# Adaptive-norm transformer block followed by a rotation from a skew matrix exponential

A Trainium2 kernel in raw Bass, and a series of changes to it. Each change is traced through the code, then its result is given.

Five engine programs run in one block and are ordered only by semaphores; `Links` adds the waits that an engine needs on its own earlier results. The sync and scalar queues load weights and inputs, and setup transposes `wskew` through PSUM banks 0 to 3, computes the modulation and gates, and forms three of the four pieces of the skew entries `v` with `generator_entries`. `paired` then pipelines attention over the samples, from step -2 to step `B + 1`, with unrolled first and last steps around a `Fori` that handles two steps per trip. The tensor engine writes the eight banks, the scalar and vector engines read them out, and the Pool engine does SBUF arithmetic. The attention steps also form the last piece, build the generator, scale it and run the Taylor terms and squarings of its exponential, and a second `paired` loop runs the MLP.

## The inputs

The reference program's inputs, by name, type and shape:

~~~text
x: float32 [16, 128, 144]
cond_1152: float32 [16, 144]
L0_cond_W_qkv: float32 [144, 432]
L0_cond_b_qkv: float32 [432]
L0_cond_W_proj: float32 [144, 144]
L0_cond_b_proj: float32 [144]
L0_cond_W_fc1: float32 [144, 576]
L0_cond_b_fc1: float32 [576]
L0_cond_W_fc2: float32 [576, 144]
L0_cond_b_fc2: float32 [144]
L0_cond_W_ada: float32 [144, 864]
L0_cond_b_ada: float32 [864]
L1_cond_P: float32 [144, 64]
L1_cond_W: float32 [2016, 144]
L1_cond_b: float32 [2016]
~~~

## The kernel

This version passes the check below. Parts that the changes do not touch are left out, as marked.

~~~python
from contextlib import ExitStack
from math import factorial
import concourse.bass as bass
from concourse import mybir
ALU = mybir.AluOpType
ACT = mybir.ActivationFunctionType
AX = mybir.AxisListType
F32 = mybir.dt.float32
BF16 = mybir.dt.bfloat16
I32 = mybir.dt.int32
class Links:
    def __init__(self, eng, sem, apart=None):
        self.eng, self.sem, self.base, self.n, self.apart = eng, sem, 0, 0, apart
    def link(self, ins):
        self.n += 1
        ins.then_inc(self.sem, 1)
        wait(self.eng, self.sem, self.base + self.n, self.apart)
    def mark(self, ins):
        self.n += 1
        ins.then_inc(self.sem, 1)
        return self.n
    def need(self, mark):
        wait(self.eng, self.sem, self.base + mark, self.apart)
    def paired(self, body, per, first, loop_first, loop_last, last):
        for b in range(first, loop_first):
            body(b, b % 2)
        with self.eng.Fori(loop_first // 2, (loop_last + 1) // 2) as i:
            outer_n, outer_base = self.n, self.base
            self.base, self.n = (i - loop_first // 2) * (2 * per) + (outer_base + outer_n), 0
            for parity in range(2):
                body(2 * i + parity, parity)
            assert self.n == 2 * per, self.n
            self.base, self.n = outer_base, outer_n
        self.n += per * (loop_last - loop_first + 1)
        for b in range(loop_last + 1, last + 1):
            body(b, b % 2)
def wait(eng, sem, value, apart=None):
    if isinstance(value, int) and value <= 0:
        return
    eng.wait_ge(sem, value)
    if apart is not None and not isinstance(value, int):
        eng.sem_inc(apart, 1)
def adaln_block_then_rotation(nc, x, cond, W_qkv, b_qkv, W_proj, b_proj, W_fc1, b_fc1, W_fc2, b_fc2,
                              W_ada, b_ada, P, W, bvec, gates_dram, out):
    B, L, C = x.shape
    H = 16
    D = C // H
    FF = W_fc1.shape[1]
    RD = P.shape[1]
    NSK = W.shape[0]
    EPS = 1e-6
    SCALE = float(D) ** -0.5
    C1, C2 = 128, C - 128
    K2 = C2 + 1
    SL = 64
    NP6 = 6 * D
    NC = B // 2
    FK = FF // 128
    FR = FF - 128 * FK
    WP = 126
    WK = NSK // WP
    QB = RD // B
    N_ID, N_ALL, N_FILL = 8, 11, 20
    SQ = 4
    DEG = 12
    THETA = 1.58
    XSQ = 12
    assert B >= DEG + SQ and L == 128 and NSK == RD * (RD - 1) // 2 and WP * WK == NSK and B % 2 == 0
    with ExitStack() as ctx:
        def sb(name, shape, dt=F32):
            return ctx.enter_context(nc.sbuf_tensor(name, shape, dt))
        def sem(name):
            return ctx.enter_context(nc.semaphore(name))
        bank = [ctx.enter_context(nc.psum_tensor(f"bank{i}", [128, 512], F32)) for i in range(8)]
        x_all = sb("x_all", [128, B, C])
        cond_sb = sb("cond_sb", [B, C])
        wada1, wada2 = sb("wada1", [C1, 6 * C]), sb("wada2", [K2, 6 * C])
        wqkv1, wqkv2 = sb("wqkv1", [C1, 3 * C]), sb("wqkv2", [128, 3 * C])
        wfc1a, wfc1b = sb("wfc1a", [C1, FF]), sb("wfc1b", [128, FF])
        wfc2a, wfc2b = sb("wfc2a", [128, FK, C]), sb("wfc2b", [FR + 1, C])
        wproj = sb("wproj", [128, 4, C])
        wskew = sb("wskew", [WP, WK, C])
        wskT1, wskT2 = sb("wskT1", [C1, NSK]), sb("wskT2", [K2, NSK])
        p1, p2 = sb("p1", [C1, 2, RD]), sb("p2", [C2, 2, RD])
        ident = sb("ident", [128, 128])
        identb = sb("identb", [128, 128], BF16)
        eye2 = sb("eye2", [128, RD])
        ones = sb("ones", [128, 32])
        halves = sb("halves", [128, 128])
# ... lines 90 to 97 left out
        mhalf = sb("mhalf", [128, B])
        mtwo = sb("mtwo", [128, 1])
        sumsel = sb("sumsel", [128, 4, 32])
        sumrow = sb("sumrow", [128, 4, 128])
        sil = sb("sil", [B, C])
        sexp = sb("sexp", [B, C])
        sT1, sT2 = sb("sT1", [C1, B]), sb("sT2", [K2, B])
        mod1, mod2 = sb("mod1", [C1, 4, B]), sb("mod2", [C2, 4, B])
        gates_sb = sb("gates_sb", [B, 2 * C])
        gates = sb("gates", [128, B, 2 * C])
        stats = sb("stats", [128, B, 6])
        mv = sb("mv", [128, B, 2])
        rstd = sb("rstd", [128, B])
# ... lines 111 to 116 left out
        QT = [[sb(f"QT{p}{n}", [128, H // 4, 128], BF16) for n in range(2)] for p in range(2)]
        KT = [[sb(f"KT{p}{n}", [128, 2, H // 4, 128], BF16) for n in range(2)] for p in range(2)]
        v144 = sb("v144", [128, C])
        V = [sb(f"V{p}", [128, H, 32]) for p in range(2)]
        nmax = sb("nmax", [128, 2, 8])
        nmr = sb("nmr", [128, 2, 8])
        NM = sb("NM", [128, 2, SL], BF16)
        NMT = sb("NMT", [128, 128], BF16)
        E = sb("E", [128, 4, 4, 128])
        Osb = sb("Osb", [128, 512])
        rsum = sb("rsum", [128, 128])
        ON = sb("ON", [128, 4, 128])
# ... lines 129 to 134 left out
        UT = sb("UT", [128, C])
        U1, U2 = sb("U1", [C1, RD]), sb("U2", [C2, RD])
        ET = sb("ET", [RD, 2, RD])
        PT = sb("PT", [RD, C])
        Z = sb("Z", [128, 3 * RD])
# ... lines 140 to 148 left out
        Dm = sb("Dm", [128, NC, RD])
        Xm = sb("Xm", [128, NC, RD])
        Ym = sb("Ym", [128, NC, RD])
        rowsq = sb("rowsq", [128, NC])
        fro = sb("fro", [128, NC])
        over = sb("over", [128, NC, XSQ])
        limit, halving = sb("limit", [128, XSQ]), sb("halving", [128, XSQ])
        nsc = sb("nsc", [128, NC])
        mstep = sb("mstep", [128, NC])
        flag = sb("flag", [1, 2], I32)
        s_ldc, s_lda, s_ldw, s_ldq, s_ldp, s_ldm, s_ldP = (
            sem(n) for n in ("s_ldc", "s_lda", "s_ldw", "s_ldq", "s_ldp", "s_ldm", "s_ldP"))
        s_ldx = [sem(f"s_ldx{n}") for n in range(4)]
        s_gst, s_gld, s_out = sem("s_gst"), sem("s_gld"), sem("s_out")
        o_dve, o_act, o_pool = sem("o_dve"), sem("o_act"), sem("o_pool")
        s_apart = [sem(f"s_apart{i}") for i in range(4)]
        k_id, k_zero, k_all, k_pad, k_fill, k_more, k_head = (sem(n) for n in ("k_id", "k_zero", "k_all", "k_pad", "k_fill", "k_more", "k_head"))
        s_sil, s_sTp, s_sT, s_adaP, s_mod, s_gsb, s_wTp, s_wTd1, s_wTd2, s_vP, s_v = (
            sem(n) for n in ("s_sil", "s_sTp", "s_sT", "s_adaP", "s_mod", "s_gsb", "s_wTp", "s_wTd1", "s_wTd2", "s_vP", "s_v"))
# ... lines 168 to 185 left out
        def slot(h):
            g, p = h // 2, h % 2
            return g, p, 2 * (g // 4) + p, g % 4
        def head(q, i):
            return 2 * (4 * (q // 2) + i) + q % 2
        def within(b, first, last):
            return not isinstance(b, int) or first <= b <= last
        def normalizing(b):
            return within(b, -2, B - 3)
        def prepares(b):
            return within(b, -1, B - 2)
        def scoring(b):
            return within(b, 0, B - 1)
        def weighing(b):
            return within(b, 1, B)
        def closing(b):
            return within(b, 2, B + 1)
        ATTENTION = (-2, 2, DEG - 1, B + 1)
        MLP = (-2, 4, B - 3, B + 2)
        def only(b, step):
            return isinstance(b, int) and b == step
        def term(b):
            return within(b, 2, DEG)
        def squaring(b):
            return isinstance(b, int) and DEG + 2 <= b < DEG + 2 + SQ
        def parts_of(stack, first, n, step):
            slots = stack[:, :, 0:NP6].rearrange("p h (s d) -> p h s d", d=D)
            return slots[:, :, first:first + (n - 1) * step + 1:step, :]
        PLACES = (((0, 3, 1), (3, 2, 2), (4, 1, 1)), ((2, 3, 1), (0, 2, 5), (1, 1, 1)))
        def heads_of(t, which):
            return t[:, which, :].rearrange("p (h a d) -> p h a d", h=H, a=1)
        block = ctx.enter_context(nc.Block())
        @block.sync
        def _(sp):
            sp.dma_start(cond_sb[:, :], cond).then_inc(s_ldc, 16)
            wv = W.rearrange("(k p) c -> p k c", p=WP)
            for n in range(4):
                sp.dma_start(wskew[:, 4 * n:4 * n + 4, :], wv[:, 4 * n:4 * n + 4, :]).then_inc(s_ldw, 16)
            sp.dma_start(wskT2[C2:K2, :], bvec.rearrange("(a n) -> a n", a=1)).then_inc(s_ldw, 16)
            xv = x.rearrange("b t c -> t b c")
            for n in range(4):
                sp.dma_start(x_all[:, 4 * n:4 * n + 4, :], xv[:, 4 * n:4 * n + 4, :]).then_inc(s_ldx[n], 16)
            sp.dma_start(wfc1a[:, :], W_fc1[0:C1, :]).then_inc(s_ldm, 16)
            sp.wait_ge(k_pad, 2)
            sp.dma_start(wfc1b[0:C2, :], W_fc1[C1:C, :]).then_inc(s_ldm, 16)
            sp.dma_start(wfc1b[C2:K2, :], b_fc1.rearrange("(a n) -> a n", a=1)).then_inc(s_ldm, 16)
            sp.dma_start(wfc2a[:, :, :], W_fc2[0:128 * FK, :].rearrange("(k p) n -> p k n", p=128)).then_inc(s_ldm, 16)
            sp.dma_start(wfc2b[0:FR, :], W_fc2[128 * FK:FF, :]).then_inc(s_ldm, 16)
            sp.dma_start(wfc2b[FR:FR + 1, :], b_fc2.rearrange("(a n) -> a n", a=1)).then_inc(s_ldm, 16)
            sp.wait_ge(k_fill, 1)
            wp = W_proj.rearrange("(a i b d) n -> i a b d n", a=2, i=4, b=2)
            for i in range(4):
                for q in range(4):
                    sp.dma_start(wproj[32 * i:32 * i + D, q, :], wp[i, q // 2, q % 2, :, :]).then_inc(s_ldp, 16)
            sp.dma_start(wproj[D:D + 1, 0, :], b_proj.rearrange("(a n) -> a n", a=1)).then_inc(s_ldp, 16)
            sp.wait_ge(s_gsb, 1)
            sp.dma_start(gates_dram, gates_sb[:, :]).then_inc(s_gst, 16)
            sp.wait_ge(s_gst, 16)
            gd = gates_dram.rearrange("(a b) n -> a (b n)", a=1)
            sp.dma_start(gates[:, :, :].rearrange("p b n -> p (b n)"),
                         gd.to_broadcast([128, B * 2 * C])).then_inc(s_gld, 16)
            def store(b):
                wait(sp, m_out, b + 1)
                sp.dma_start(out[bass.ds(b, 1), :, :].rearrange("a t c -> t (a c)"),
                             x_all[:, bass.ds(b, 1), :].rearrange("p a c -> p (a c)")).then_inc(s_out, 16)
            store(0)
            with sp.Fori(1, B) as b:
                store(b)
            sp.wait_ge(s_out, 16 * B)
        @block.gpsimd
        def _(pool):
# ... lines 257 to 259 left out
            def make(ins, done):
                made[done] = made.get(done, 0) + 1
                ins.then_inc(done, 1)
                pool.wait_ge(done, made[done])
            def diagonal(t, own=slice(0, 128)):
                size = t.shape[1]
                make(nc.gpsimd.affine_select(out=t, in_=zeros[own, 0:size], compare_op=ALU.not_equal, fill=1.0,
                                             base=0, pattern=[[-1, size]], channel_multiplier=1), k_id)
            def below_diagonal(t, own, fill):
                make(nc.gpsimd.affine_select(out=t, in_=zeros[own, 0:RD], compare_op=ALU.is_ge, fill=fill,
                                             base=0, pattern=[[1, RD]], channel_multiplier=-1), k_id)
# ... lines 271 to 295 left out
            def inverse_roots(seen, n, done):
                wait(pool, seen, n, s_apart[0])
                var = mv[:, :, 1:2].rearrange("p b a -> p (b a)")
                link(nc.gpsimd.tensor_scalar(rstd[:, :], var, EPS, None, ALU.add))
                nc.gpsimd.tensor_tensor(rstd[:, :], rstd[:, :], mhalf[:, :], ALU.pow).then_inc(done, 1)
            inverse_roots(s_var1, 1, s_rstd1)
            def rest(b, which, stack):
                wait(pool, s_hi, 2 * b + 1 + which, s_apart[0])
                wait(pool, s_lo, 2 * b, s_apart[0])
                nc.gpsimd.tensor_tensor(heads_of(res, which), heads_of(qk32, which),
                                        parts_of(stack, PLACES[which][0][0], 1, 1), ALU.subtract).then_inc(s_rest, 1)
            def low(b, which, stack):
                wait(pool, s_mid, 2 * b + 1 + which, s_apart[0])
                nc.gpsimd.tensor_tensor(parts_of(stack, *PLACES[which][2]), heads_of(res, which),
                                        parts_of(stack, PLACES[which][1][0], 1, 1), ALU.subtract).then_inc(s_lo, 1)
            def selector(k, n):
                wait(pool, s_Brow, k - 3, s_apart[0])
                nc.gpsimd.tensor_copy(sel[:, n, :], ident[:, bass.ds(k, 1)].to_broadcast([128, 128])).then_inc(s_sel, 1)
            def square_root(k):
                wait(pool, s_Gstep, k + 1, s_apart[0])
                at = bass.ds(k, 1)
                link(nc.gpsimd.tensor_tensor(root[:, at], rec[:, at], mhalf[:, 0:1], ALU.pow))
                nc.gpsimd.tensor_tensor(nroot2[:, at], root[:, at], mtwo[:, :], ALU.mult).then_inc(s_root, 1)
            def masked_column(k):
                wait(pool, s_Bstep, k, s_apart[0])
                nc.gpsimd.tensor_tensor(zm[:, :], Z[:, bass.ds(k + 2 * RD, 1)], negmask[:, bass.ds(k, 1)],
                                        ALU.mult).then_inc(s_zm, 1)
            def coefficient(b):
                nc.gpsimd.tensor_tensor(ckI[:, :], ident[:, :], coef[:, bass.ds(b - 2, 1)].to_broadcast([128, 128]),
                                        ALU.mult).then_inc(s_ck, 1)
            def spread_values(b, parity):
                wait(pool, s_v144, b + 1, s_apart[0])
                wait(pool, s_pv, 4 * b - 4, s_apart[0])
                nc.gpsimd.tensor_copy(V[parity][:, :, 0:D], v144[:, :].rearrange("p (h d) -> p h d", h=H)).then_inc(s_V, 1)
            def added(b):
                wait(pool, s_pr, b + 2, s_apart[0])
                xb = x_all[:, bass.ds(b, 1), :].rearrange("p a c -> p (a c)")
                nc.gpsimd.tensor_tensor(xb, xb, tmp[:, :], ALU.add).then_inc(s_x1, 1)
# ... lines 334 to 360 left out
            link(nc.gpsimd.tensor_scalar(usc[:, 3:4], usc[:, 1:2], 0.0, -2.0, ALU.is_ge, ALU.mult))
            nc.gpsimd.tensor_scalar(usc[:, 0:1], usc[:, 3:4], 1.0, usc[:, 2:3], ALU.add, ALU.mult).then_inc(s_usc, 1)
            inverse_roots(s_var2, 1, s_rstd2)
        @block.scalar
        def _(act):
            lk = Links(act, o_act)
            link = lk.link
            act.dma_start(wada1[:, :], W_ada[0:C1, :]).then_inc(s_lda, 16)
            act.dma_start(wada2[0:C2, :], W_ada[C1:C, :]).then_inc(s_lda, 16)
            act.dma_start(wada2[C2:K2, :], b_ada.rearrange("(a n) -> a n", a=1)).then_inc(s_lda, 16)
            for p in range(2):
                act.dma_start(p1[:, p, :], P[0:C1, :]).then_inc(s_ldP, 16)
                act.dma_start(p2[:, p, :], P[C1:C, :]).then_inc(s_ldP, 16)
            act.dma_start(wqkv1[:, :], W_qkv[0:C1, :]).then_inc(s_ldq, 16)
            act.wait_ge(k_pad, 1)
            act.dma_start(wqkv2[0:C2, :], W_qkv[C1:C, :]).then_inc(s_ldq, 16)
            act.dma_start(wqkv2[C2:K2, :], b_qkv.rearrange("(a n) -> a n", a=1)).then_inc(s_ldq, 16)
            act.wait_ge(s_ldc, 16)
            nc.scalar.activation(sexp[:, :], cond_sb[:, :], ACT.Exp, scale=-1.0).then_inc(s_sil, 1)
            act.wait_ge(k_all, 6)
            nc.scalar.activation(headsel[:, :, :, :].rearrange("p a g t -> p (a g) t"),
                                 hs[:, :, :].rearrange("p a (g t) -> p (a g) t", t=1).to_broadcast([128, 16, 128]),
                                 ACT.Copy).then_inc(k_head, 1)
            for n in range(4):
                wait(act, s_wTp, n + 1)
                nc.scalar.activation(wskT1[:, 504 * n:504 * n + 504], bank[2 * (n % 2)][:, 0:504], ACT.Copy).then_inc(s_wTd1, 1)
            def evacuated(M, bk, seen, n, done):
                act.wait_ge(seen, n)
                nc.scalar.activation(M[:, :, :].rearrange("p c n -> p (c n)"), bank[bk][:, :], ACT.Copy).then_inc(done, 1)
            def generator_entries(first, last):
                for n in range(first, last):
                    wait(act, s_vP, n + 1)
                    nc.scalar.activation(v[:, 1 + 504 * n:505 + 504 * n], bank[5 - 2 * (n % 2)][0:B, 0:504],
                                         ACT.Copy).then_inc(s_v, 1)
            def modulated(b, tp, done, free, freed, row, src):
                wait(act, tp, b + 1)
                wait(act, free, freed)
                for t, m, n in ((hT1[:, :], mod1, C1), (hT2[0:C2, :], mod2, C2)):
                    nc.scalar.activation(t, src[0:n, (0 if n == C1 else 128):(128 if n == C1 else 256)], ACT.Identity,
                                         bias=m[:, row, bass.ds(b, 1)], scale=m[:, row + 1, bass.ds(b, 1)]).then_inc(done, 1)
            def attention(b, parity):
                if weighing(b):
                    act.wait_ge(s_nmT, b)
                    wait(act, s_ST, 4 * b - 4)
                    nc.scalar.activation(NMT[:, :], bank[0][:, 256:320].bitcast(BF16), ACT.Copy).then_inc(s_NMT, 1)
                if prepares(b):
                    wait(act, s_qkv, b + 2)
                    wait(act, s_rest, 2 * b + 2)
                    nc.scalar.activation(qk32[:, 0, :], bank[1][:, 0:C], ACT.Copy, scale=SCALE).then_inc(s_qk32, 1)
                    nc.scalar.activation(qk32[:, 1, :], bank[1][:, C:2 * C], ACT.Copy).then_inc(s_qk32, 1)
                if scoring(b):
                    stacks_transposed(b, parity, 1)
                if prepares(b):
                    wait(act, s_QKp, 2 * b + 2)
                    wait(act, s_qk32, 2 * b + 4)
                    for which, stack in enumerate((qs, ks)):
                        place = PLACES[which][0]
                        nc.scalar.activation(parts_of(stack, *place), heads_of(qk32, which).to_broadcast([128, H, place[1], D]),
                                             ACT.Copy).then_inc(s_hi, 1)
                if only(b, -1):
                    generator_entries(3, 4)
                if closing(b):
                    act.wait_ge(s_pv, 4 * b - 4)
                    nc.scalar.activation(Osb[:, :], bank[5][:, :], ACT.Copy).then_inc(s_O, 1)
                if weighing(b):
                    exponentials(b - 1, 0)
                if prepares(b):
                    for which, stack in enumerate((qs, ks)):
                        place = PLACES[which][1]
                        wait(act, s_rest, 2 * b + 3 + which)
                        nc.scalar.activation(parts_of(stack, *place), heads_of(res, which).to_broadcast([128, H, place[1], D]),
                                             ACT.Copy).then_inc(s_mid, 1)
                if weighing(b):
                    exponentials(b - 1, 1)
                if squaring(b):
                    evacuated(Xm, 0, s_Xp, b - DEG - 1, s_X)
                    evacuated(Ym, 2, s_Xp, b - DEG - 1, s_Y)
                if prepares(b):
                    wait(act, s_V, b + 1)
                    nc.scalar.activation(v144[:, :], bank[1][:, 2 * C:3 * C], ACT.Copy).then_inc(s_v144, 1)
                    stacks_transposed(b + 1, 1 - parity, 0)
                if term(b):
# ... lines 443 to 451 left out
            def exponentials(b, q):
                act.wait_ge(s_ST, 4 * b + q + 1)
                wait(act, s_sums, b)
                nc.scalar.activation(E[:, q, :, :].rearrange("p i t -> p (i t)"), bank[4][:, :],
                                     ACT.Exp).then_inc(s_E, 1)
            def stacks_transposed(b, parity, n):
                wait(act, s_QKp, 2 * b + n + 1)
                wait(act, s_ST, 4 * b - 6 + 2 * n)
                nc.scalar.activation(QT[parity][n][:, :, :].rearrange("p g t -> p (g t)"),
                                     bank[2][:, 0:256].bitcast(BF16), ACT.Copy).then_inc(s_QKT, 1)
                for p in range(2):
                    own = slice(64 * p, 64 * p + 64)
                    nc.scalar.activation(KT[parity][n][own, p, :, :].rearrange("p g t -> p (g t)"),
                                         bank[2][own, 256:512].bitcast(BF16), ACT.Copy).then_inc(s_QKT, 1)
            act.wait_ge(s_mod, 4)
            act.wait_ge(k_all, N_ALL)
            act.wait_ge(k_fill, N_FILL)
            generator_entries(0, 3)
            lk.paired(attention, 0, *ATTENTION)
            def gelu(b, parity):
                wait(act, m_fc1, b + 1)
                wait(act, m_fc2, b - 1)
                nc.scalar.activation(gT[parity][:, 0:FK, :].rearrange("p k t -> p (k t)"), bank[1][:, :],
                                     ACT.Gelu_apprx_tanh).then_inc(m_gT, 1)
                nc.scalar.activation(gT[parity][0:FR, FK, :], bank[2][0:FR, 0:128], ACT.Gelu_apprx_tanh).then_inc(m_gT, 1)
            def mlp(b, parity):
                if within(b, 0, B - 1):
                    gelu(b, parity)
                if within(b, -1, B - 2):
                    modulated(b + 1, m_xnT, m_hT, m_fc1, b + 1, 2, bank[0])
            lk.paired(mlp, 0, *MLP)
        @block.vector
        def _(dve):
            lk = Links(dve, o_dve)
            link = lk.link
            TT, TS, STT = nc.vector.tensor_tensor, nc.vector.tensor_scalar, nc.vector.scalar_tensor_tensor
            def flat(t):
                return t[:, :, :].rearrange("p c n -> p (c n)")
            def fill(t, value):
                nc.vector.memset(t, value).then_inc(k_fill, 1)
            fill(wproj[:, :, :], 0.0)
            fill(sT2[:, :], 1.0)
            fill(mhalf[:, :], -0.5)
            fill(mtwo[:, :], -2.0)
            fill(v[:, 0:1], 0.0)
            fill(ones[:, :], 1.0)
            fill(A0[:, :, :], 0.0)
# ... lines 499 to 506 left out
                fill(V[p][:, :, :], 0.0)
                fill(gT[p][:, FK, :], 1.0)
            fill(sumsel[:, :, :], 1.0)
            fill(sumrow[:, :, :], 0.0)
            for k in range(DEG - 1):
                lk.mark(nc.vector.memset(coef[:, k:k + 1], 1.0 / factorial(DEG - 2 - k)))
            for i in range(XSQ):
                lk.mark(nc.vector.memset(limit[:, i:i + 1], 2 * (THETA * 2 ** (SQ + i)) ** 2))
                lk.mark(nc.vector.memset(halving[:, i:i + 1], 0.5 ** (i + 1)))
            dve.wait_ge(k_fill, N_FILL)
            for p in range(2):
                lk.mark(nc.vector.memset(V[p][:, :, D:D + 1], 1.0))
                lk.mark(nc.vector.memset(halves[64 * p:64 * p + 64, 64 * p:64 * p + 64], 1.0))
            link(nc.vector.memset(sumsel[:, :, 0:4], 0.0))
            for q in range(4):
                ins = nc.vector.memset(sumsel[:, q, q:q + 1], 1.0)
            link(ins)
            dve.wait_ge(k_id, N_ID)
            dve.wait_ge(s_Gp, 1)
            nc.vector.tensor_copy(Z[:, 0:RD], bank[7][:, 0:RD]).then_inc(s_Z, 1)
# ... lines 527 to 531 left out
            link(nc.vector.reciprocal(sexp[:, :], sexp[:, :]))
            TT(sil[:, :], cond_sb[:, :], sexp[:, :], ALU.mult).then_inc(s_sil, 1)
            dve.wait_ge(s_sTp, 1)
            dve.wait_ge(k_id, N_ID)
            nc.vector.tensor_copy(sT1[:, :], bank[6][0:C1, 0:B]).then_inc(s_sT, 1)
            nc.vector.tensor_copy(sT2[0:C2, :], bank[6][0:C2, B:2 * B]).then_inc(s_sT, 1)
            for n in range(4):
                wait(dve, s_wTp, n + 1)
                nc.vector.tensor_copy(wskT2[0:C2, 504 * n:504 * n + 504],
                                      bank[1 + 2 * (n % 2)][0:C2, 0:504]).then_inc(s_wTd2, 1)
                dve.wait_ge(s_ldx[n], 16)
                for b in range(4 * n, 4 * n + 4):
                    ins = nc.vector.bn_stats(stats[:, b, :], x_all[:, b, :])
            link(ins)
            for b in range(B):
                ins = nc.vector.bn_aggr(mv[:, b, :], stats[:, b, :])
            ins.then_inc(s_var1, 1)
            dve.wait_ge(s_adaP, 1)
            for m, n, o in ((mod1, C1, 0), (mod2, C2, 64)):
                ps = bank[6][0:n, o:o + 4 * B].rearrange("p (k a b) -> p k a b", k=2, a=2)
                mm = m[:, :, :].rearrange("p (k a) b -> p k a b", k=2)
                nc.vector.tensor_copy(mm[:, :, 0, :], ps[:, :, 0, :]).then_inc(s_mod, 1)
                TS(mm[:, :, 1, :], ps[:, :, 1, :], 1.0, None, ALU.add).then_inc(s_mod, 1)
            nc.vector.tensor_copy(gates_sb[:, :], bank[6][0:B, 128:128 + 2 * C]).then_inc(s_gsb, 1)
            link(nc.vector.tensor_copy(eye8[:, :, :], eye2[:, :].rearrange("p (a n) -> p a n", a=1).to_broadcast([128, 8, RD])))
            dve.sem_inc(k_more, 1)
            def triangles():
                dve.wait_ge(s_LP, 1)
                TT(A0[:, :, 0:RD - 1].rearrange("p c i -> p i c"),
                   bank[4][:, 0:(RD - 1) * NC].rearrange("p (i c) -> p i c", c=NC),
                   lower[:, 0:RD - 1].rearrange("p (i a) -> p i a", a=1).to_broadcast([128, RD - 1, NC]),
                   ALU.mult).then_inc(s_L, 1)
            def generator():
                dve.wait_ge(s_LTp, 1)
                link(TT(flat(Bm), flat(A0), bank[6][:, :], ALU.subtract))
                link(TT(flat(A0), flat(Bm), flat(Bm), ALU.mult))
                nc.vector.tensor_reduce(rowsq[:, :], A0[:, :, :], AX.X, ALU.add).then_inc(s_rsq, 1)
            eye_c = eye2[:, :].rearrange("p (a n) -> p a n", a=1).to_broadcast([128, NC, RD])
            def scaled():
                dve.wait_ge(s_frp, 1)
                link(nc.vector.tensor_copy(fro[:, :], bank[6][:, 0:NC]))
                def each(t):
                    return t[:, :].rearrange("p (a i) -> p a i", a=1).to_broadcast([128, NC, XSQ])
                link(TT(over[:, :, :], fro[:, :].rearrange("p (c a) -> p c a", a=1).to_broadcast([128, NC, XSQ]),
                        each(limit), ALU.is_gt))
                link(TT(over[:, :, :], over[:, :, :], each(halving), ALU.mult))
                link(nc.vector.tensor_reduce(nsc[:, :], over[:, :, :], AX.X, ALU.add))
                link(TS(nsc[:, :], nsc[:, :], -(0.5 ** SQ), 0.5 ** SQ, ALU.mult, ALU.add))
                TT(Bm[:, :, :], Bm[:, :, :], nsc[:, :].rearrange("p (c a) -> p c a", a=1).to_broadcast([128, NC, RD]),
                   ALU.mult).then_inc(s_Bs, 1)
                dve.wait_ge(s_Bs, 1)
                link(TS(flat(Ym), flat(Bm), -1.0 / factorial(DEG), None, ALU.mult))
                STT(Ym[:, :, :], eye_c, 1.0 / factorial(DEG - 1), Ym[:, :, :], ALU.mult, ALU.add).then_inc(s_Y, 1)
            def any_over():
                dve.wait_ge(s_anyp, 1)
                link(nc.vector.tensor_reduce(nsc[0:32, 0:1], bank[6][0:32, NC:2 * NC], AX.X, ALU.add))
                nc.vector.tensor_copy(flag[0:1, 0:1], nsc[0:1, 0:1]).then_inc(s_flag, 1)
                dve.wait_ge(s_flag, 1)
                dve.sem_inc(s_pr, 1)
            def more_squarings_then_R():
                dve.wait_ge(s_flag, 1)
                dve.wait_ge(s_Y, DEG + SQ)
                dve.wait_ge(s_X, 1 + SQ)
                more_squarings = dve.value_load(flag[0:1, 0:1])
                with dve.If(more_squarings > 0):
                    with dve.Fori(0, XSQ) as i:
                        wait(dve, s_xsp, i + 1)
                        take, keep = mstep[:, :], nsc[:, :]
                        o = over[:, :, bass.ds(i, 1)].rearrange("p c a -> p (c a)")
                        TS(take, o, 0.0, None, ALU.is_gt).then_inc(s_xd, 1)
                        TS(keep, o, 0.0, None, ALU.is_equal).then_inc(s_xd, 1)
                        wait(dve, s_xd, 8 * i + 2)
                        tb, kb = (t.rearrange("p (c a) -> p c a", a=1).to_broadcast([128, NC, RD]) for t in (take, keep))
                        for M, bk, T in ((Xm, 4, A0), (Ym, 5, Dm)):
                            TT(T[:, :, :], bank[bk][:, :].rearrange("p (c n) -> p c n", c=NC), tb, ALU.mult).then_inc(s_xd, 1)
                            TT(M[:, :, :], M[:, :, :], kb, ALU.mult).then_inc(s_xd, 1)
                        wait(dve, s_xd, 8 * i + 6)
                        TT(flat(Xm), flat(Xm), flat(A0), ALU.add).then_inc(s_xd, 1)
                        TT(flat(Ym), flat(Ym), flat(Dm), ALU.add).then_inc(s_xd, 1)
                        wait(dve, s_xd, 8 * i + 8)
                        dve.sem_inc(s_xs, 1)
                TT(Xm[:, :, :], Xm[:, :, :], eye_c, ALU.subtract).then_inc(s_R, 1)
# ... lines 614 to 648 left out
            def gated(b):
                dve.wait_ge(s_proj, b + 1)
                TT(tmp[:, :], bank[6][:, 0:C],
                   gates[:, bass.ds(b, 1), 0:C].rearrange("p a c -> p (a c)"), ALU.mult).then_inc(s_pr, 1)
            def statistics(b):
                dve.wait_ge(s_x1, b + 1)
                nc.vector.bn_stats(stats[:, bass.ds(b, 1), :].rearrange("p a c -> p (a c)"),
                                   x_all[:, bass.ds(b, 1), :].rearrange("p a c -> p (a c)")).then_inc(s_st1, 1)
            def reciprocal_sums(b):
                dve.wait_ge(s_sums, b + 1)
                nc.vector.reciprocal(rsum[:, :], bank[6][:, 0:128]).then_inc(s_rsum, 1)
            def divided(b):
                dve.wait_ge(s_O, b + 1)
                dve.wait_ge(s_div, b + 1)
                TT(ON[:, :, :].rearrange("p q t -> p (q t)"), Osb[:, :], bank[6][:, :], ALU.mult).then_inc(s_on, 1)
            def attention(b, parity):
                for q in range(4):
# ... lines 666 to 686 left out
                    if q == 0 and only(b, 1):
                        generator()
                    if q == 2 and only(b, 1):
                        scaled()
                    if q == 3 and only(b, 1):
                        any_over()
                        dve.wait_ge(s_gld, 16)
            def maxima_parts(b):
                dve.wait_ge(s_max, 4 * b + 4)
                wait(dve, s_nmT, b)
                parts = NM[:, :, 0:24].rearrange("p s (g r) -> p s g r", r=3)
                link(nc.vector.tensor_copy(parts[:, :, :, 0], nmax[:, :, :]))
                link(TT(nmr[:, :, :], nmax[:, :, :], parts[:, :, :, 0], ALU.subtract))
                link(nc.vector.tensor_copy(parts[:, :, :, 1], nmr[:, :, :]))
                TT(parts[:, :, :, 2], nmr[:, :, :], parts[:, :, :, 1], ALU.subtract).then_inc(s_nm, 1)
            dve.wait_ge(s_rstd1, 1)
            dve.wait_ge(k_all, N_ALL)
            lk.paired(attention, 3 + 7 * 4, *ATTENTION)
            more_squarings_then_R()
            dve.wait_ge(s_st1, B)
            for b in range(B):
                ins = nc.vector.bn_aggr(mv[:, b, :], stats[:, b, :])
            ins.then_inc(s_var2, 1)
            dve.wait_ge(s_diag, 2)
# ... lines 711 to 716 left out
            dve.wait_ge(s_usc, 1)
            TS(UT[:, :], bank[1][:, 0:C], usc[:, 0:1], None, ALU.mult).then_inc(s_UT, 1)
            dve.wait_ge(s_rstd2, 1)
            dve.wait_ge(s_Up, 1)
            nc.vector.tensor_copy(U1[:, :], bank[1][:, 0:RD]).then_inc(s_U, 1)
            nc.vector.tensor_copy(U2[:, :], bank[1][0:C2, RD:2 * RD]).then_inc(s_U, 1)
            for p in range(2):
                dve.wait_ge(s_Mp, p + 1)
# ... lines 725 to 754 left out
        def _(pe):
            mm = nc.tensor.matmul
            pe.wait_ge(s_ldP, 64)
            pe.wait_ge(k_id, N_ID)
            pe.wait_ge(k_fill, N_FILL)
            def twice(t):
                return t.rearrange("p a n -> p (a n)")
# ... lines 762 to 764 left out
            mm(bank[7][0:RD, 2 * RD:2 * RD + C1], p1[:, 0, :], ident[:, :], start=True, stop=True)
            mm(bank[7][0:RD, 2 * RD + C1:2 * RD + C], p2[:, 0, :], ident[0:C2, 0:C2], start=True, stop=True).then_inc(s_Gp, 1)
            pe.wait_ge(s_sil, 2)
            pe.transpose(bank[6][0:C1, 0:B], sil[:, 0:C1], ident[0:B, 0:B])
            pe.transpose(bank[6][0:C2, B:2 * B], sil[:, C1:C], ident[0:B, 0:B]).then_inc(s_sTp, 1)
            for n in range(4):
                pe.wait_ge(s_ldw, 80)
                wait(pe, s_wTd1, n - 1)
                wait(pe, s_wTd2, n - 1)
                for j in range(4):
                    pe.transpose(bank[2 * (n % 2)][:, WP * j:WP * j + WP], wskew[:, 4 * n + j, 0:C1], ident[0:WP, 0:WP])
                    ins = pe.transpose(bank[1 + 2 * (n % 2)][0:C2, WP * j:WP * j + WP], wskew[:, 4 * n + j, C1:C],
                                       ident[0:WP, 0:WP])
                ins.then_inc(s_wTp, 1)
            pe.wait_ge(s_sT, 2)
            pe.wait_ge(s_lda, 48)
            for kind, col in enumerate((0, 1, 3, 4)):
                for o, c0, n in ((0, 0, C1), (64, C1, C2)):
                    cols = slice(col * C + c0, col * C + c0 + n)
                    dst = bank[6][0:n, o + B * kind:o + B * kind + B]
                    mm(dst, wada1[:, cols], sT1[:, :], start=True, stop=False)
                    mm(dst, wada2[:, cols], sT2[:, :], start=False, stop=True)
            for n, col in enumerate((2, 5)):
                dst = bank[6][0:B, 128 + C * n:128 + C * n + C]
                mm(dst, sT1[:, :], wada1[:, col * C:col * C + C], start=True, stop=False)
                ins = mm(dst, sT2[:, :], wada2[:, col * C:col * C + C], start=False, stop=True)
            ins.then_inc(s_adaP, 1)
            def generator_entries(first, last):
                for n in range(first, last):
                    wait(pe, s_v, n - 1)
                    dst = bank[5 - 2 * (n % 2)][0:B, 0:504]
                    mm(dst, sT1[:, :], wskT1[:, 504 * n:504 * n + 504], start=True, stop=False)
                    mm(dst, sT2[:, :], wskT2[:, 504 * n:504 * n + 504], start=False, stop=True).then_inc(s_vP, 1)
            def both(c):
                for p in range(2):
                    yield slice(64 * p, 64 * p + 64), slice(RD * c, RD * c + RD)
            def product(bk, lhs, rhs):
# ... lines 802 to 804 left out
                return ins
            def windows(first, last):
                for i in range(first, last):
                    at = (RD - 1) * i - i * (i - 1) // 2 - i
                    for p in range(2):
                        ins = mm(bank[4][64 * p:64 * p + RD, NC * i:NC * i + NC], v[:, at:at + RD],
                                 ident[0:B, p:B:2], start=True, stop=True)
                if last == RD - 1:
                    ins.then_inc(s_LP, 1)
# ... lines 814 to 818 left out
            def horner(b):
                pe.wait_ge(s_ck, b - 1)
                pe.wait_ge(s_Y, b - 1)
                wait(pe, s_NMT, b)
                mm(bank[0][:, :], ckI[:, :], eye8[:, :, :].rearrange("p c n -> p (c n)"), start=True, stop=False)
                for c in range(NC):
                    for own, cols in both(c):
                        ins = mm(bank[0][own, cols], Bm[own, c, :], Ym[own, c, :], start=False, stop=(c == NC - 1))
                ins.then_inc(s_typ, 1)
# ... lines 828 to 862 left out
            def scores_T(q, b, parity):
                wait(pe, s_NMT, b + 1)
                wait(pe, s_E, 4 * b + q)
                for i in range(4):
                    dst = bank[4][:, 128 * i:128 * i + 128]
                    mm(dst, KT[parity][q // 2][:, q % 2, i, :], QT[parity][q // 2][:, i, :], start=True, stop=False)
                    ins = mm(dst, headsel[:, q % 2, 4 * (q // 2) + i, :], NMT[:, :], start=False, stop=True)
                ins.then_inc(s_ST, 1)
# ... lines 871 to 897 left out
            def B_row(k, n):
                wait(pe, s_Bstep, k)
                mm(bank[7][:, 2 * RD:3 * RD], sel[:, n, :], Z[:, 2 * RD:3 * RD], start=True, stop=True).then_inc(s_Brow, 1)
            def projection(b):
                pe.wait_ge(s_on, b + 1)
                for q in range(4):
                    ins = mm(bank[6][:, 0:C], ON[:, q, :], wproj[:, q, :], start=(q == 0), stop=(q == 3))
                ins.then_inc(s_proj, 1)
            def attention(b, parity):
                for q in range(4):
# ... lines 908 to 945 left out
                    if q == 1 and closing(b):
                        division(b - 2)
                    if weighing(b):
                        scores_T(q, b - 1, 1 - parity)
                    if q == 2 and closing(b):
                        projection(b - 2)
                    if only(b, -1) and q == 0:
                        generator_entries(3, 4)
                    if only(b, -1) and q < 2:
                        pe.wait_ge(s_v, 3 + q)
                        windows(16 * q, 16 * q + 16)
                    if only(b, 0):
                        windows(32 + 8 * q, min(40 + 8 * q, RD - 1))
                    if q == 1 and term(b):
                        horner(b)
                    if q == 1 and only(b, DEG + 1):
                        pe.wait_ge(s_Y, DEG)
                        pe.wait_ge(s_NMT, b)
                        matrices_T(Ym, 0, s_typ)
                    if q == 1 and squaring(b):
                        squared(b)
                    if q == 1 and only(b, 1):
                        pe.wait_ge(s_rsq, 1)
                        mm(bank[6][:, 0:NC], halves[:, :], rowsq[:, :], start=True, stop=True).then_inc(s_frp, 1)
                    if q == 3 and only(b, 1):
                        pe.wait_ge(s_Bs, 1)
                        mm(bank[6][0:32, NC:2 * NC], ones[:, :], over[:, :, 0], start=True, stop=True).then_inc(s_anyp, 1)
                        pe.wait_ge(s_ldp, 16 * 17)
            pe.wait_ge(s_ldq, 48)
            pe.wait_ge(k_all, N_ALL)
            pe.wait_ge(k_more, 1)
            pe.wait_ge(s_wTd1, 4)
            pe.wait_ge(s_wTd2, 4)
            pe.wait_ge(k_head, 1)
            pe.wait_ge(s_Z, 4)
            generator_entries(0, 3)
            paired(pe, attention, *ATTENTION)
            pe.wait_ge(s_flag, 1)
            pe.wait_ge(s_X, 1 + SQ)
            pe.wait_ge(s_Y, DEG + SQ)
            pe.wait_ge(s_E, 4 * B)
            pe.wait_ge(s_O, B)
# ... lines 988 to 1004 left out
            pe.transpose(bank[1][:, 0:RD], UT[0:RD, 0:C1], ident[0:RD, 0:RD])
            pe.transpose(bank[1][0:C2, RD:2 * RD], UT[0:RD, C1:C], ident[0:RD, 0:RD]).then_inc(s_Up, 1)
            pe.wait_ge(s_pr, B + 1)
            pe.wait_ge(s_R, 1)
# ... lines 1009 to 1061 left out
def paired(eng, body, *steps):
    Links(eng, None).paired(body, 0, *steps)
_INS = ["x", "cond_1152", "L0_cond_W_qkv", "L0_cond_b_qkv", "L0_cond_W_proj", "L0_cond_b_proj", "L0_cond_W_fc1",
        "L0_cond_b_fc1", "L0_cond_W_fc2", "L0_cond_b_fc2", "L0_cond_W_ada", "L0_cond_b_ada", "L1_cond_P", "L1_cond_W",
        "L1_cond_b"]
def kernel(**inputs):
# ... lines 1068 to 1073 left out
    for name in _INS:
        a = _np.ascontiguousarray(inputs[name])
        arrays[f"in_{name}_dram"] = a
        args.append(nc.dram_tensor(f"in_{name}_dram", a.shape, _mybir.dt.from_np(a.dtype), kind="ExternalInput").ap())
    B, L, C = inputs["x"].shape
    args.append(nc.dram_tensor("gates_dram", (B, 2 * C), _mybir.dt.float32, kind="Internal").ap())
    args.append(nc.dram_tensor("out_dram", (B, L, C), _mybir.dt.float32, kind="ExternalOutput").ap())
# ... lines 1081 to 1084 left out
~~~

## The check

Each version is built for the chip and then run in the instruction-level simulator with its race detector on. The run must end, and the outputs must be finite and agree with the reference within bounds. A version can fail by a data race (a PSUM bank conflict among them), a semaphore race, a deadlock, NaN or inf, wrong values, a read of memory that it has not written, or a refusal by the build. The simulator fills memory that was never written with NaN and refuses most reads of bytes that still belong to an earlier tile.

## Change 1, to the kernel above

~~~diff
--- before.py
+++ after.py
@@ -152,7 +152,6 @@
         rowsq = sb("rowsq", [128, NC])
         fro = sb("fro", [128, NC])
         over = sb("over", [128, NC, XSQ])
-        limit, halving = sb("limit", [128, XSQ]), sb("halving", [128, XSQ])
         nsc = sb("nsc", [128, NC])
         mstep = sb("mstep", [128, NC])
         flag = sb("flag", [1, 2], I32)
@@ -390,8 +389,7 @@
             def generator_entries(first, last):
                 for n in range(first, last):
                     wait(act, s_vP, n + 1)
-                    nc.scalar.activation(v[:, 1 + 504 * n:505 + 504 * n], bank[5 - 2 * (n % 2)][0:B, 0:504],
-                                         ACT.Copy).then_inc(s_v, 1)
+                    nc.scalar.activation(v[:, 1 + 504 * n:505 + 504 * n], bank[4 + n % 2][0:B, 0:504], ACT.Copy).then_inc(s_v, 1)
             def modulated(b, tp, done, free, freed, row, src):
                 wait(act, tp, b + 1)
                 wait(act, free, freed)
@@ -418,7 +416,7 @@
                         nc.scalar.activation(parts_of(stack, *place), heads_of(qk32, which).to_broadcast([128, H, place[1], D]),
                                              ACT.Copy).then_inc(s_hi, 1)
                 if only(b, -1):
-                    generator_entries(3, 4)
+                    generator_entries(0, 2)
                 if closing(b):
                     act.wait_ge(s_pv, 4 * b - 4)
                     nc.scalar.activation(Osb[:, :], bank[5][:, :], ACT.Copy).then_inc(s_O, 1)
@@ -430,6 +428,8 @@
                         wait(act, s_rest, 2 * b + 3 + which)
                         nc.scalar.activation(parts_of(stack, *place), heads_of(res, which).to_broadcast([128, H, place[1], D]),
                                              ACT.Copy).then_inc(s_mid, 1)
+                if only(b, -1):
+                    generator_entries(2, 4)
                 if weighing(b):
                     exponentials(b - 1, 1)
                 if squaring(b):
@@ -466,7 +466,6 @@
             act.wait_ge(s_mod, 4)
             act.wait_ge(k_all, N_ALL)
             act.wait_ge(k_fill, N_FILL)
-            generator_entries(0, 3)
             lk.paired(attention, 0, *ATTENTION)
             def gelu(b, parity):
                 wait(act, m_fc1, b + 1)
@@ -510,9 +509,6 @@
             fill(sumrow[:, :, :], 0.0)
             for k in range(DEG - 1):
                 lk.mark(nc.vector.memset(coef[:, k:k + 1], 1.0 / factorial(DEG - 2 - k)))
-            for i in range(XSQ):
-                lk.mark(nc.vector.memset(limit[:, i:i + 1], 2 * (THETA * 2 ** (SQ + i)) ** 2))
-                lk.mark(nc.vector.memset(halving[:, i:i + 1], 0.5 ** (i + 1)))
             dve.wait_ge(k_fill, N_FILL)
             for p in range(2):
                 lk.mark(nc.vector.memset(V[p][:, :, D:D + 1], 1.0))
@@ -570,11 +566,9 @@
             def scaled():
                 dve.wait_ge(s_frp, 1)
                 link(nc.vector.tensor_copy(fro[:, :], bank[6][:, 0:NC]))
-                def each(t):
-                    return t[:, :].rearrange("p (a i) -> p a i", a=1).to_broadcast([128, NC, XSQ])
-                link(TT(over[:, :, :], fro[:, :].rearrange("p (c a) -> p c a", a=1).to_broadcast([128, NC, XSQ]),
-                        each(limit), ALU.is_gt))
-                link(TT(over[:, :, :], over[:, :, :], each(halving), ALU.mult))
+                for i in range(XSQ):
+                    ins = TS(over[:, :, i], fro[:, :], 2 * (THETA * 2 ** (SQ + i)) ** 2, 0.5 ** (i + 1), ALU.is_gt, ALU.mult)
+                link(ins)
                 link(nc.vector.tensor_reduce(nsc[:, :], over[:, :, :], AX.X, ALU.add))
                 link(TS(nsc[:, :], nsc[:, :], -(0.5 ** SQ), 0.5 ** SQ, ALU.mult, ALU.add))
                 TT(Bm[:, :, :], Bm[:, :, :], nsc[:, :].rearrange("p (c a) -> p c a", a=1).to_broadcast([128, NC, RD]),
@@ -690,7 +684,6 @@
                         scaled()
                     if q == 3 and only(b, 1):
                         any_over()
-                        dve.wait_ge(s_gld, 16)
             def maxima_parts(b):
                 dve.wait_ge(s_max, 4 * b + 4)
                 wait(dve, s_nmT, b)
@@ -701,6 +694,7 @@
                 TT(parts[:, :, :, 2], nmr[:, :, :], parts[:, :, :, 1], ALU.subtract).then_inc(s_nm, 1)
             dve.wait_ge(s_rstd1, 1)
             dve.wait_ge(k_all, N_ALL)
+            dve.wait_ge(s_gld, 16)
             lk.paired(attention, 3 + 7 * 4, *ATTENTION)
             more_squarings_then_R()
             dve.wait_ge(s_st1, B)
@@ -792,7 +786,7 @@
             def generator_entries(first, last):
                 for n in range(first, last):
                     wait(pe, s_v, n - 1)
-                    dst = bank[5 - 2 * (n % 2)][0:B, 0:504]
+                    dst = bank[4 + n % 2][0:B, 0:504]
                     mm(dst, sT1[:, :], wskT1[:, 504 * n:504 * n + 504], start=True, stop=False)
                     mm(dst, sT2[:, :], wskT2[:, 504 * n:504 * n + 504], start=False, stop=True).then_inc(s_vP, 1)
             def both(c):
@@ -949,13 +943,11 @@
                         scores_T(q, b - 1, 1 - parity)
                     if q == 2 and closing(b):
                         projection(b - 2)
-                    if only(b, -1) and q == 0:
-                        generator_entries(3, 4)
                     if only(b, -1) and q < 2:
-                        pe.wait_ge(s_v, 3 + q)
-                        windows(16 * q, 16 * q + 16)
+                        generator_entries(2 * q, 2 * q + 2)
                     if only(b, 0):
-                        windows(32 + 8 * q, min(40 + 8 * q, RD - 1))
+                        pe.wait_ge(s_v, 4)
+                        windows(16 * q, min(16 * q + 16, RD - 1))
                     if q == 1 and term(b):
                         horner(b)
                     if q == 1 and only(b, DEG + 1):
@@ -970,7 +962,6 @@
                     if q == 3 and only(b, 1):
                         pe.wait_ge(s_Bs, 1)
                         mm(bank[6][0:32, NC:2 * NC], ones[:, :], over[:, :, 0], start=True, stop=True).then_inc(s_anyp, 1)
-                        pe.wait_ge(s_ldp, 16 * 17)
             pe.wait_ge(s_ldq, 48)
             pe.wait_ge(k_all, N_ALL)
             pe.wait_ge(k_more, 1)
@@ -978,7 +969,7 @@
             pe.wait_ge(s_wTd2, 4)
             pe.wait_ge(k_head, 1)
             pe.wait_ge(s_Z, 4)
-            generator_entries(0, 3)
+            pe.wait_ge(s_ldp, 16 * 17)
             paired(pe, attention, *ATTENTION)
             pe.wait_ge(s_flag, 1)
             pe.wait_ge(s_X, 1 + SQ)
~~~

The change runs all four `generator_entries` pieces at step -1 through banks 4 and 5, moves every `windows` call to step 0, compares `fro` with immediates instead of tables, and moves two load waits ahead of the loop. Two things are to be checked: whether `s_vP` and `s_v` order these pieces without a cycle, and whether the reduction in `scaled` sees every column of `over`.

Piece `n` passes through `bank[4 + n % 2]`: the tensor engine increments `s_vP`, then the scalar engine waits for `n + 1`, copies into `v` and increments `s_v`. `wait(pe, s_v, n - 1)` is empty for pieces 0 and 1 and asks 1 and 2 for pieces 2 and 3, so each bank is read out before it is overwritten. The scalar engine's first call stands where `generator_entries(3, 4)` stood, whose copy the old `pe.wait_ge(s_v, 3 + q)` at `q == 1` already needed. Its second call needs `s_vP` 3 and 4, and of the copies into `v` those pieces wait for the first two alone. There is no cycle, and `pe.wait_ge(s_v, 4)` puts `windows` behind all 2016 entries and the last read of bank 4.

In `scaled`, 12 `TS` calls write one column of `over` each, and `link(ins)` covers the twelfth. The Trainium skill's page "VectorE: DVE Perf Modes" states that a semaphore or one intervening vector operation removes the stale read. Column 11 has the semaphore, and columns 0 to 10 come before it in the vector engine's strict FIFO queue, so the wait on the twelfth operation covers them too and `tensor_reduce` sees all 12.

Verdict: it passes the check.

Result: the version passed the check.

## Change 2, on top of change 1

~~~diff
--- before.py
+++ after.py
@@ -155,9 +155,8 @@
         nsc = sb("nsc", [128, NC])
         mstep = sb("mstep", [128, NC])
         flag = sb("flag", [1, 2], I32)
-        s_ldc, s_lda, s_ldw, s_ldq, s_ldp, s_ldm, s_ldP = (
-            sem(n) for n in ("s_ldc", "s_lda", "s_ldw", "s_ldq", "s_ldp", "s_ldm", "s_ldP"))
-        s_ldx = [sem(f"s_ldx{n}") for n in range(4)]
+        s_ldc, s_lda, s_ldw, s_ldx, s_ldq, s_ldp, s_ldm, s_ldP = (
+            sem(n) for n in ("s_ldc", "s_lda", "s_ldw", "s_ldx", "s_ldq", "s_ldp", "s_ldm", "s_ldP"))
         s_gst, s_gld, s_out = sem("s_gst"), sem("s_gld"), sem("s_out")
         o_dve, o_act, o_pool = sem("o_dve"), sem("o_act"), sem("o_pool")
         s_apart = [sem(f"s_apart{i}") for i in range(4)]
@@ -223,7 +222,7 @@
             sp.dma_start(wskT2[C2:K2, :], bvec.rearrange("(a n) -> a n", a=1)).then_inc(s_ldw, 16)
             xv = x.rearrange("b t c -> t b c")
             for n in range(4):
-                sp.dma_start(x_all[:, 4 * n:4 * n + 4, :], xv[:, 4 * n:4 * n + 4, :]).then_inc(s_ldx[n], 16)
+                sp.dma_start(x_all[:, 4 * n:4 * n + 4, :], xv[:, 4 * n:4 * n + 4, :]).then_inc(s_ldx, 16)
             sp.dma_start(wfc1a[:, :], W_fc1[0:C1, :]).then_inc(s_ldm, 16)
             sp.wait_ge(k_pad, 2)
             sp.dma_start(wfc1b[0:C2, :], W_fc1[C1:C, :]).then_inc(s_ldm, 16)
@@ -535,7 +534,7 @@
                 wait(dve, s_wTp, n + 1)
                 nc.vector.tensor_copy(wskT2[0:C2, 504 * n:504 * n + 504],
                                       bank[1 + 2 * (n % 2)][0:C2, 0:504]).then_inc(s_wTd2, 1)
-                dve.wait_ge(s_ldx[n], 16)
+                dve.wait_ge(s_ldx, 16 * (n + 1))
                 for b in range(4 * n, 4 * n + 4):
                     ins = nc.vector.bn_stats(stats[:, b, :], x_all[:, b, :])
             link(ins)
@@ -784,6 +783,8 @@
                 ins = mm(dst, sT2[:, :], wada2[:, col * C:col * C + C], start=False, stop=True)
             ins.then_inc(s_adaP, 1)
             def generator_entries(first, last):
+                pe.wait_ge(s_wTd1, 4)
+                pe.wait_ge(s_wTd2, 4)
                 for n in range(first, last):
                     wait(pe, s_v, n - 1)
                     dst = bank[4 + n % 2][0:B, 0:504]
@@ -965,8 +966,6 @@
             pe.wait_ge(s_ldq, 48)
             pe.wait_ge(k_all, N_ALL)
             pe.wait_ge(k_more, 1)
-            pe.wait_ge(s_wTd1, 4)
-            pe.wait_ge(s_wTd2, 4)
             pe.wait_ge(k_head, 1)
             pe.wait_ge(s_Z, 4)
             pe.wait_ge(s_ldp, 16 * 17)
~~~

The change replaces the four `s_ldx` semaphores with one that is awaited at rising multiples of 16, and moves the waits on `s_wTd1` and `s_wTd2` into `generator_entries`. Two things are to be checked: whether `s_ldx` at `16 * (n + 1)` proves that piece `n` of `x_all` has landed, and whether banks 0 to 3 have been read out before attention's first steps write them.

The sync engine issues four loads of `x_all` with no wait between them, and each adds 16 to `s_ldx`. The Trainium skill's page "DMA: Bandwidth & Descriptors" says that up to 16 DMA engines finish independently and each posts its own +1. The vector engine's wait at `n = 0` asks for 16 while 64 increments are in flight. Twelve from piece 0 and four from piece 1 also make 16, and `bn_stats` then reads parts of `x_all[:, 0:4, :]` that have not landed. The waits for 32 and 48 have the same gap; only 64 means what it says.

For the banks, the transposing loop has waited for `s_wTd1` 2 at most, and the waits for 4 now stand inside `generator_entries`, at step -1. The scalar engine's read of piece 2 from bank 0 is unordered against attention's first steps, a second fault. It is met later: the tensor engine enters attention behind `k_more`, which the vector engine increments after all four `s_ldx` waits. The semaphore race at the first `s_ldx` wait comes first.

Verdict: it fails with a semaphore race.

Result: the version failed with a semaphore race.

~~~text
SemaphoreRace: DVE (I-1564) waits for semaphore $103 s_ldx >= 16, which can be met by SP (I-58) (incremented it to 16) and also by SP (I-61) (incremented it to 64): on hardware the wait may pass after either.
~~~

## Change 3, to the kernel above

~~~diff
--- before.py
+++ after.py
@@ -60,7 +60,7 @@
     WP = 126
     WK = NSK // WP
     QB = RD // B
-    N_ID, N_ALL, N_FILL = 8, 11, 20
+    N_ID, N_ALL, N_FILL = 8, 11, 21
     SQ = 4
     DEG = 12
     THETA = 1.58
@@ -80,7 +80,7 @@
         wfc2a, wfc2b = sb("wfc2a", [128, FK, C]), sb("wfc2b", [FR + 1, C])
         wproj = sb("wproj", [128, 4, C])
         wskew = sb("wskew", [WP, WK, C])
-        wskT1, wskT2 = sb("wskT1", [C1, NSK]), sb("wskT2", [K2, NSK])
+        wskT1, wskT2 = sb("wskT1", [C1, NSK]), sb("wskT2", [128, NSK])
         p1, p2 = sb("p1", [C1, 2, RD]), sb("p2", [C2, 2, RD])
         ident = sb("ident", [128, 128])
         identb = sb("identb", [128, 128], BF16)
@@ -101,7 +101,7 @@
         sumrow = sb("sumrow", [128, 4, 128])
         sil = sb("sil", [B, C])
         sexp = sb("sexp", [B, C])
-        sT1, sT2 = sb("sT1", [C1, B]), sb("sT2", [K2, B])
+        sT1, sT2 = sb("sT1", [C1, B]), sb("sT2", [128, B])
         mod1, mod2 = sb("mod1", [C1, 4, B]), sb("mod2", [C2, 4, B])
         gates_sb = sb("gates_sb", [B, 2 * C])
         gates = sb("gates", [128, B, 2 * C])
@@ -156,8 +156,8 @@
         nsc = sb("nsc", [128, NC])
         mstep = sb("mstep", [128, NC])
         flag = sb("flag", [1, 2], I32)
-        s_ldc, s_lda, s_ldw, s_ldq, s_ldp, s_ldm, s_ldP = (
-            sem(n) for n in ("s_ldc", "s_lda", "s_ldw", "s_ldq", "s_ldp", "s_ldm", "s_ldP"))
+        s_ldc, s_lda, s_ldw, s_ldb, s_ldq, s_ldp, s_ldm, s_ldP = (
+            sem(n) for n in ("s_ldc", "s_lda", "s_ldw", "s_ldb", "s_ldq", "s_ldp", "s_ldm", "s_ldP"))
         s_ldx = [sem(f"s_ldx{n}") for n in range(4)]
         s_gst, s_gld, s_out = sem("s_gst"), sem("s_gld"), sem("s_out")
         o_dve, o_act, o_pool = sem("o_dve"), sem("o_act"), sem("o_pool")
@@ -221,10 +221,11 @@
             wv = W.rearrange("(k p) c -> p k c", p=WP)
             for n in range(4):
                 sp.dma_start(wskew[:, 4 * n:4 * n + 4, :], wv[:, 4 * n:4 * n + 4, :]).then_inc(s_ldw, 16)
-            sp.dma_start(wskT2[C2:K2, :], bvec.rearrange("(a n) -> a n", a=1)).then_inc(s_ldw, 16)
             xv = x.rearrange("b t c -> t b c")
             for n in range(4):
                 sp.dma_start(x_all[:, 4 * n:4 * n + 4, :], xv[:, 4 * n:4 * n + 4, :]).then_inc(s_ldx[n], 16)
+            sp.wait_ge(k_fill, 1)
+            sp.dma_start(wskT2[C2:K2, :], bvec.rearrange("(a n) -> a n", a=1)).then_inc(s_ldb, 16)
             sp.dma_start(wfc1a[:, :], W_fc1[0:C1, :]).then_inc(s_ldm, 16)
             sp.wait_ge(k_pad, 2)
             sp.dma_start(wfc1b[0:C2, :], W_fc1[C1:C, :]).then_inc(s_ldm, 16)
@@ -232,7 +233,7 @@
             sp.dma_start(wfc2a[:, :, :], W_fc2[0:128 * FK, :].rearrange("(k p) n -> p k n", p=128)).then_inc(s_ldm, 16)
             sp.dma_start(wfc2b[0:FR, :], W_fc2[128 * FK:FF, :]).then_inc(s_ldm, 16)
             sp.dma_start(wfc2b[FR:FR + 1, :], b_fc2.rearrange("(a n) -> a n", a=1)).then_inc(s_ldm, 16)
-            sp.wait_ge(k_fill, 1)
+            sp.wait_ge(k_fill, 2)
             wp = W_proj.rearrange("(a i b d) n -> i a b d n", a=2, i=4, b=2)
             for i in range(4):
                 for q in range(4):
@@ -489,6 +490,7 @@
                 return t[:, :, :].rearrange("p c n -> p (c n)")
             def fill(t, value):
                 nc.vector.memset(t, value).then_inc(k_fill, 1)
+            fill(wskT2[:, :], 0.0)
             fill(wproj[:, :, :], 0.0)
             fill(sT2[:, :], 1.0)
             fill(mhalf[:, :], -0.5)
@@ -768,7 +770,7 @@
             pe.transpose(bank[6][0:C1, 0:B], sil[:, 0:C1], ident[0:B, 0:B])
             pe.transpose(bank[6][0:C2, B:2 * B], sil[:, C1:C], ident[0:B, 0:B]).then_inc(s_sTp, 1)
             for n in range(4):
-                pe.wait_ge(s_ldw, 80)
+                pe.wait_ge(s_ldw, 64)
                 wait(pe, s_wTd1, n - 1)
                 wait(pe, s_wTd2, n - 1)
                 for j in range(4):
@@ -783,11 +785,11 @@
                     cols = slice(col * C + c0, col * C + c0 + n)
                     dst = bank[6][0:n, o + B * kind:o + B * kind + B]
                     mm(dst, wada1[:, cols], sT1[:, :], start=True, stop=False)
-                    mm(dst, wada2[:, cols], sT2[:, :], start=False, stop=True)
+                    mm(dst, wada2[:, cols], sT2[0:K2, :], start=False, stop=True)
             for n, col in enumerate((2, 5)):
                 dst = bank[6][0:B, 128 + C * n:128 + C * n + C]
                 mm(dst, sT1[:, :], wada1[:, col * C:col * C + C], start=True, stop=False)
-                ins = mm(dst, sT2[:, :], wada2[:, col * C:col * C + C], start=False, stop=True)
+                ins = mm(dst, sT2[0:K2, :], wada2[:, col * C:col * C + C], start=False, stop=True)
             ins.then_inc(s_adaP, 1)
             def generator_entries(first, last):
                 for n in range(first, last):
@@ -971,14 +973,15 @@
                         pe.wait_ge(s_Bs, 1)
                         mm(bank[6][0:32, NC:2 * NC], ones[:, :], over[:, :, 0], start=True, stop=True).then_inc(s_anyp, 1)
                         pe.wait_ge(s_ldp, 16 * 17)
+            pe.wait_ge(s_wTd1, 4)
+            pe.wait_ge(s_wTd2, 4)
+            pe.wait_ge(s_ldb, 16)
+            generator_entries(0, 3)
             pe.wait_ge(s_ldq, 48)
             pe.wait_ge(k_all, N_ALL)
             pe.wait_ge(k_more, 1)
-            pe.wait_ge(s_wTd1, 4)
-            pe.wait_ge(s_wTd2, 4)
             pe.wait_ge(k_head, 1)
             pe.wait_ge(s_Z, 4)
-            generator_entries(0, 3)
             paired(pe, attention, *ATTENTION)
             pe.wait_ge(s_flag, 1)
             pe.wait_ge(s_X, 1 + SQ)
~~~

The change extends `wskT2` and `sT2` to 128 partitions, zero-fills `wskT2` before its bias row is loaded under `s_ldb`, and issues the first three `generator_entries` ahead of several waits. Two things are to be checked: whether the fill, the bias load and the copies into `wskT2` are ordered and the added rows contribute zero, and whether the earlier entries find banks 3 and 5 free.

`fill(wskT2[:, :], 0.0)` is the vector engine's first fill, and its queue is strict FIFO, so `k_fill` 1 means that this fill is done. The sync engine waits for that before the bias load into row `C2`, and for 2 before loading `wproj`, the second fill. The copies into `wskT2[0:C2, ...]` come after `dve.wait_ge(k_fill, N_FILL)`, now 21, and touch other rows than the load. The tensor engine waits for `s_ldb` 16, `s_wTd1` 4 and `s_wTd2` 4 before reading. From row `K2` on, `sT2` holds 1.0 and `wskT2` holds 0.0, so the products are zero. The `wada2` matmuls take `sT2[0:K2, :]`, and `s_ldw` 64 counts the four `wskew` loads.

Entries 0 and 2 use bank 5 and entry 1 uses bank 3. No earlier printed line uses bank 5, and `s_wTd2` 4 shows bank 3 read out. Entry 2 waits for `s_v` 1, the copy of entry 0. The scalar engine reaches that copy after `s_mod`, `k_all` and `k_fill`; `s_mod` follows `s_adaP`, which the tensor engine has already incremented.

Verdict: it passes the check.

Result: the version passed the check.
